# A change to a kernel

A Trainium2 kernel in raw Bass. Each change is traced through the code before it is run; then its result is given, and at the end why.

## The reference

~~~python
import numpy as np
import jax
import jax.numpy as jnp
def _softmax(x, axis=-1):
    return jax.nn.softmax(x, axis=axis)
def _gelu(x):
    return jax.nn.gelu(x, approximate=True)
def _silu(x):
    return jax.nn.silu(x)
def _sigmoid(x):
    return jax.nn.sigmoid(x)
def _layernorm(x, axis=-1, eps=1e-05):
    m = jnp.mean(x, axis=axis, keepdims=True)
    v = jnp.var(x, axis=axis, keepdims=True)
    return (x - m) / jnp.sqrt(v + eps)
def _scatter_add(tgt, idx, src, axis=0):
    return tgt.at[idx].add(src)
def _segment_sum(src, seg, n):
    return jax.ops.segment_sum(src, seg, n)
kernel_name = 'mk_adj_preln_d1_adj_r2_a017d9'
def setup_inputs(seed: int=0):
    np.random.seed(seed)
    _w = jnp.asarray
    def _rec_inputs():
        import jax
        import jax.numpy as jnp
        _gk = jax.random.key(seed)
        x = -0.0002928 + 1 * jax.random.normal(jax.random.fold_in(_gk, 1), (8192, 256), jnp.float32)
        _w = (1.0 + jnp.arange(8192, dtype=jnp.float32)) ** (-0.5)
        _w = _w / _w.mean()
        _pij = jnp.clip(0.000244141 * _w[:, None] * _w[None, :], 0.0, 1.0)
        _a = jax.random.uniform(jax.random.fold_in(_gk, 2), (8192, 8192)) < _pij
        _a = jnp.logical_or(_a, jnp.eye(8192, dtype=bool))
        _af = _a.astype(jnp.float32)
        _af = _af * jax.random.uniform(jax.random.fold_in(_gk, 3), (8192, 8192), jnp.float32, 0.05, 1)
        adj = _af
        return (x, adj)
    x, adj = _rec_inputs()
    def _L0_gnn_setup():
        import jax, jax.numpy as jnp
        import numpy as np
        EPS = 1e-08
        key = jax.random.key(seed)
        k1, k2, k3, k4 = jax.random.split(key, 4)
        N, IN, OUT = (4096, 256, 256)
        x = jax.random.normal(k1, (N, IN), dtype=jnp.float32)
        adj = jax.random.uniform(k2, (N, N), dtype=jnp.float32)
        W = jax.random.normal(k3, (OUT, IN), dtype=jnp.float32) * (1.0 / np.sqrt(IN))
        b = jax.random.normal(k4, (OUT,), dtype=jnp.float32) * 0.01
        return {'x': x, 'adj': adj, 'W': W, 'b': b}
    _L0_gnn_all = _L0_gnn_setup()
    _L0_gnn_in = {k: v for k, v in _L0_gnn_all.items() if k in ('W', 'b')}
    del _L0_gnn_all
    return {'x': x, 'adj': adj, 'L0_gnn_W': _L0_gnn_in['W'], 'L0_gnn_b': _L0_gnn_in['b']}
def reference(x, adj, L0_gnn_W, L0_gnn_b):
    import jax
    import jax.numpy as jnp
    def _L0_gnn_ref(x, adj, W, b):
        import jax, jax.numpy as jnp
        import numpy as np
        EPS = 1e-08
        deg = adj.sum(axis=1)
        dis = (deg + EPS) ** (-0.5)
        a_norm = dis[:, None] * adj * dis[None, :]
        h = a_norm @ x
        return h @ W.T + b
    h = jnp.maximum(_layernorm(x, axis=-1), 0.0)
    x = x + _L0_gnn_ref(h, adj, L0_gnn_W, L0_gnn_b)
    return x
_drawn_inputs = setup_inputs
def setup_inputs(seed=0):
    import zlib
    import numpy as np
    out = dict(_drawn_inputs(seed))
    spreads = {}
    factors = {'L0_gnn_b': 7.393}
    for name, (base, spread) in spreads.items():
        noise = np.random.default_rng([zlib.crc32(name.encode()), seed]).standard_normal(out[name].shape)
        drawn = base * np.exp(spread * noise) if base else spread * noise
        out[name] = jnp.asarray(drawn.astype(out[name].dtype))
    for name, factor in factors.items():
        out[name] = (out[name] * factor).astype(out[name].dtype)
    return out
~~~

## The kernel

This version passes the check below.

~~~python
from contextlib import ExitStack
import concourse.bass as bass
from concourse import mybir
F32 = mybir.dt.float32
F32R = mybir.dt.float32r
ALU = mybir.AluOpType
ACT = mybir.ActivationFunctionType
AX_X = mybir.AxisListType.X
LN_EPS = 1e-5
DEG_EPS = 1e-8
def gnn_block_kernel(nc, x, adj, W, b, out, part_dram):
    N, FD = x.shape
    T = 128
    B = 32
    Q = T // B
    S = 4
    UC = 1024
    RUN = UC // Q
    M = UC // T
    NC = N // UC
    HC = 2
    G = S * HC
    NQ = N // (S * T)
    QP = NQ // NC
    FH = FD // T
    ACT_SUMS = 3
    assert QP == 2 and FH == 2 and NC == 8 and M == HC * 4
    L_UNITS = QP * NC * (NC - 1) // 2
    UNITS = L_UNITS + QP * NC * (NC + 1) // 2
    L_TURNS = NQ - QP
    FIRST_M = NC
    D_UNITS = NC + QP * NC * (NC - 1) // 2
    def counted(eng, name, start):
        reg = eng.alloc_register(name)
        eng.reg_mov(reg, start)
        return reg
    adj_rows = adj.rearrange("(r p) c -> p r c", p=T)
    adj_blocks = adj.rearrange("(r b i) (c a l) -> r c a i b l", b=Q, i=B, a=Q, l=RUN)
    x_rows = x.rearrange("(r p) f -> p r f", p=T)
    x_cols = x.rearrange("(c a m j) f -> c a j m f", a=Q, m=M, j=B)
    out_rows = out.rearrange("(r p) f -> p r f", p=T)
    with ExitStack() as ctx:
        def sb(name, shape, dt=F32):
            return ctx.enter_context(nc.sbuf_tensor(name, shape, dt))
        def pb(name, shape):
            return ctx.enter_context(nc.psum_tensor(name, shape, F32))
        def sem(name):
            return ctx.enter_context(nc.semaphore(name))
        hs = sb("hs", [T, NC * M, 2 * FD], F32R)
        mt = sb("mt", [T, S, UC])
        dt_ = sb("dt_", [T, S, UC])
        tt = sb("tt", [T, 2, UC])
        hi = sb("hi", [T, 4, 4 * T], F32R)
        lo = sb("lo", [T, 4, 4 * T], F32R)
        lsum = sb("lsum", [T, QP, S * Q * NC])
        dsum = sb("dsum", [T, QP, S * NC])
        z = sb("z", [T, QP, S * Q])
        dq = sb("dq", [T, QP, S])
        nx = sb("nx", [T, M, FD])
        part = sb("part", [T, S, FD])
        b_bc = sb("b_bc", [T, FD])
        w_sb = sb("w_sb", [T, FH, FD])
        wT = sb("wT", [T, FH, FD])
        totT = sb("totT", [T, FH, T])
        ident = sb("ident", [T, T])
        same = sb("same", [T, T])
        zeros = sb("zeros", [T, T], F32R)
        stats = sb("stats", [T, M, 6])
        mv = sb("mv", [T, M, 2])
        vare = sb("vare", [T, M])
        rstd = sb("rstd", [T, M])
        dege = sb("dege", [T, QP * S * Q])
        disq = sb("disq", [T, QP * S * Q])
        mhalf = sb("mhalf", [T, QP * S * Q])
        disx = sb("disx", [T, M])
        dis = sb("dis", [T, NQ * S])
        tot = dt_[:, 0, :].rearrange("p (s f) -> p s f", s=S)
        xb = dt_[:, 1, :].rearrange("p (s f) -> p s f", s=S)
        acc = [pb(f"acc{s}", [T, 512]) for s in range(S)]
        fin_t = pb("fin_t", [T, 512])
        fin_o = pb("fin_o", [T, 512])
        deg_ps = pb("deg_ps", [T, 512])
        m_loaded = [sem(f"m_loaded{s}") for s in range(S)]
        p0_loaded = [sem(f"p0_loaded{s}") for s in range(S)]
        d_loaded = [sem(f"d_loaded{s}") for s in range(S)]
        tt_ready = sem("tt_ready")
        hi_ready = sem("hi_ready")
        lo_ready = sem("lo_ready")
        pieces_used = sem("pieces_used")
        m_summed = sem("m_summed")
        m_summed_dve = sem("m_summed_dve")
        p0_summed = sem("p0_summed")
        d_summed = sem("d_summed")
        quad_summed = sem("quad_summed")
        dsum_clear = sem("dsum_clear")
        z_ready = sem("z_ready")
        spread_ready = sem("spread_ready")
        dege_ready = sem("dege_ready")
        disq_ready = sem("disq_ready")
        disx_ready = sem("disx_ready")
        dis_ready = sem("dis_ready")
        nx_loaded = sem("nx_loaded")
        stats_done = sem("stats_done")
        mv_done = sem("mv_done")
        vare_ready = sem("vare_ready")
        rstd_ready = sem("rstd_ready")
        nx_scaled = sem("nx_scaled")
        nx_ready = sem("nx_ready")
        hs_hi = sem("hs_hi")
        hs_ready = sem("hs_ready")
        half_read = sem("half_read")
        acc_read = sem("acc_read")
        part_stored = sem("part_stored")
        zero_stored = sem("zero_stored")
        tot_loaded = sem("tot_loaded")
        tot_used = sem("tot_used")
        totT_ready = sem("totT_ready")
        fin_ready = sem("fin_ready")
        xb_loaded = sem("xb_loaded")
        xb_ready = sem("xb_ready")
        o_ready = sem("o_ready")
        o_stored = sem("o_stored")
        w_loaded = sem("w_loaded")
        b_loaded = sem("b_loaded")
        wT_psum = sem("wT_psum")
        wT_ready = sem("wT_ready")
        ident_ready = sem("ident_ready")
        same_ready = sem("same_ready")
        fills_ready = sem("fills_ready")
        SAME_STEPS = 2 * Q
        FILLS = 5
        block = ctx.enter_context(nc.Block())
        @block.sync
        def _(sp):
            def load_p0(R, c, t, s):
                if t > 0:
                    sp.wait_ge(p0_summed, (t - 1) * S + s + 1)
                sp.dma_start(mt[:, s, :], adj_rows[:, R * S + s, c * UC:(c + 1) * UC]).then_inc(p0_loaded[s], 16)
            def load_m(R, c, u1, s, summed=True):
                src = adj_blocks[bass.ds(R * S + s, 1), bass.ds(c, 1)].rearrange("r c a i b l -> (r c a) i b l")
                sp.compute_val(src.offset * 4)
                if u1 is None:
                    sp.wait_ge(p0_summed, (FIRST_M - 1) * S + s + 1)
                else:
                    turned = sp.compute_val(u1 * S + (s + 1))
                    sums = sp.compute_val(u1 * ACT_SUMS + (s + 1))
                    sums_dve = sp.compute_val(u1 + 1)
                    sp.wait_ge(tt_ready, turned)
                    if summed and s < ACT_SUMS:
                        sp.wait_ge(m_summed, sums)
                    elif summed:
                        sp.wait_ge(m_summed_dve, sums_dve)
                for b_ in range(Q):
                    sp.dma_start(mt[:, s, b_ * RUN:(b_ + 1) * RUN], src[:, :, b_, :]).then_inc(m_loaded[s], 16)
            def load_d(R, c, d1, s):
                src = adj_rows[:, bass.ds(R * S + s, 1), bass.ds(c * UC, UC)]
                sp.compute_val(src.offset * 4)
                if d1 is not None:
                    sp.wait_ge(d_summed, d1 * S + (s + 1))
                sp.dma_start(dt_[:, s:s + 1, :], src).then_inc(d_loaded[s], 16)
            def both(R, i, u1, d1):
                for s in range(S):
                    load_m(R, i, u1, s)
                    load_d(R, NC - 1 - i, d1, s)
            u_reg = counted(sp, "sp_u", 0)
            d_reg = counted(sp, "sp_d", NC - 1)
            def loop_both(R, first, end):
                with sp.Fori(first, end) as i:
                    both(R, i, sp.snap(u_reg), sp.snap(d_reg))
                    sp.reg_add(u_reg, u_reg, 1)
                    sp.reg_add(d_reg, d_reg, 1)
            def loop_only_d(R, first, end):
                with sp.Fori(first, end) as i:
                    for s in range(S):
                        load_d(R, NC - 1 - i, sp.snap(d_reg), s)
                    sp.reg_add(d_reg, d_reg, 1)
            def loop_only_m(R, first, end, summed=True):
                with sp.Fori(first, end) as c:
                    for s in range(S):
                        load_m(R, c, sp.snap(u_reg), s, summed)
                    sp.reg_add(u_reg, u_reg, 1)
            for R in range(QP):
                for i in range(NC // 2):
                    t = R * (NC // 2) + i
                    for s in range(S):
                        load_d(R, NC - 1 - i, t - 1 if t > 0 else None, s)
                        load_p0(R, i, t, s)
            both(QP, 0, None, NC - 1)
            sp.reg_add(d_reg, d_reg, 1)
            loop_only_d(QP, 1, NC - 1)
            loop_both(QP + 1, 0, 1)
            loop_only_d(QP + 1, 1, NC - 1)
            with sp.Fori(2, NC // 2) as P:
                with sp.Fori(0, QP) as h:
                    loop_both(P * QP + h, 0, P)
                    loop_only_d(P * QP + h, P, NC - P)
            with sp.Fori(0, QP) as h:
                loop_both(NC // 2 * QP + h, 0, NC // 2)
            with sp.Fori(NC // 2 + 1, NC) as P:
                with sp.Fori(0, QP) as h:
                    loop_both(P * QP + h, 0, NC - P)
                    loop_only_m(P * QP + h, NC - P, P)
            for s in range(S):
                load_m(0, 0, L_UNITS - 1, s)
            sp.reg_mov(u_reg, L_UNITS)
            loop_only_m(0, 1, NC, summed=False)
            loop_only_m(1, 0, NC, summed=False)
            with sp.Fori(1, NC) as P:
                with sp.Fori(0, QP) as h:
                    loop_only_m(P * QP + h, P, NC, summed=False)
        @block.tensor
        def _(pe):
            def products(u, c, k):
                s, half = k // HC, k % HC
                pe.wait_ge(lo_ready, u * G + (k + 1))
                for j in range(4):
                    tile = c * M + (half * 4 + j)
                    pe.matmul(acc[s][:, :], hi[:, k % 4, j * T:(j + 1) * T], hs[:, bass.ds(tile, 1), :],
                              start=False, stop=True, skip_group_check=True)
                    last = pe.matmul(acc[s][:, 0:FD], lo[:, k % 4, j * T:(j + 1) * T], hs[:, bass.ds(tile, 1), 0:FD],
                                     start=False, stop=True, skip_group_check=True)
                last.then_inc(pieces_used, 1)
            def clear(turn, s):
                if not (isinstance(turn, int) and turn == 0):
                    pe.wait_ge(acc_read, (turn - 1) * S + (s + 1))
                pe.matmul(acc[s][:, 0:2], zeros[:, :], zeros[:, 0:2], start=True, stop=True, skip_group_check=True)
            def spread(P):
                pe.wait_ge(z_ready, (P + 1) * (QP * Q))
                pe.matmul(deg_ps[:, 0:QP * S * Q], same[:, :], z[:, :, :], start=True, stop=True
                          ).then_inc(spread_ready, 1)
            def turn_total(n, s):
                pe.wait_ge(acc_read, (n + L_TURNS) * S + (s + 1))
                for f in range(FH):
                    last = pe.transpose(fin_t[:, f * T:(f + 1) * T], tot[:, s, f * T:(f + 1) * T], ident[:, :])
                last.then_inc(tot_used, 1)
            def times_w(n, s):
                pe.wait_ge(totT_ready, n * S + (s + 1))
                if not (isinstance(n, int) and n == 0 and s == 0):
                    pe.wait_ge(o_ready, n * S + s)
                for f in range(FH):
                    last = pe.matmul(fin_o[:, 0:FD], totT[:, f, :], wT[:, f, :], start=(f == 0), stop=(f == FH - 1))
                last.then_inc(fin_ready, 1)
            def unit(u, c, turn=None, finish=None, spreads=None, new_h=False):
                if new_h:
                    pe.wait_ge(hs_ready, (c + 1) * M)
                for k in range(G):
                    if turn is not None and k % HC == 0:
                        clear(turn, k // HC)
                    products(u, c, k)
                    if spreads is not None and k == 0:
                        spread(spreads)
                    if finish is not None:
                        if 2 <= k <= 5:
                            times_w(finish, k - 2)
                        if 1 <= k <= 4:
                            turn_total(finish, k - 1)
            pe.wait_ge(ident_ready, 2)
            pe.wait_ge(same_ready, SAME_STEPS)
            pe.wait_ge(fills_ready, FILLS)
            pe.wait_ge(w_loaded, 16)
            for f in range(FH):
                for o in range(FH):
                    last = pe.transpose(fin_t[:, (f * FH + o) * T:(f * FH + o + 1) * T],
                                        w_sb[:, o, f * T:(f + 1) * T], ident[:, :])
            last.then_inc(wT_psum, 1)
            pe.wait_ge(wT_ready, 1)
            spread(0)
            for h in range(QP):
                unit(h, 0, turn=h, new_h=True)
            u_reg = counted(pe, "pe_u", QP)
            def next_unit(c, **kw):
                unit(pe.snap(u_reg), c, **kw)
                pe.reg_add(u_reg, u_reg, 1)
            def loop_units(first, end, new_h=False):
                with pe.Fori(first, end) as c:
                    next_unit(c, new_h=new_h)
            with pe.Fori(2, NC) as P:
                for h in range(QP):
                    next_unit(0, turn=P * QP + (h - QP), spreads=P - 1 if h == 0 else None)
                    loop_units(1, P, new_h=True)
            unit(L_UNITS, 0, turn=L_TURNS, spreads=NC - 1)
            pe.reg_mov(u_reg, L_UNITS + 1)
            loop_units(1, NC, new_h=True)
            next_unit(0, turn=L_TURNS + 1, finish=0)
            loop_units(1, NC)
            with pe.Fori(1, NC - 1) as P:
                for h in range(QP):
                    next_unit(P, turn=P * QP + (h + L_TURNS), finish=P * QP + (h - 1))
                    loop_units(P + 1, NC)
            for h in range(QP):
                R = NQ - QP + h
                unit(UNITS - QP + h, NC - 1, turn=L_TURNS + R, finish=R - 1)
            for s in range(S):
                turn_total(NQ - 1, s)
                times_w(NQ - 1, s)
        @block.scalar
        def _(act):
            def upper(u, k):
                g = u * G + k
                s, half = k // HC, k % HC
                if half == 0:
                    act.wait_ge(tt_ready, u * S + (s + 1))
                if not (isinstance(u, int) and u == 0 and k < 4):
                    act.wait_ge(pieces_used, g - 3)
                nc.scalar.activation(hi[:, k % 4, :], tt[:, s % 2, half * 4 * T:(half + 1) * 4 * T], ACT.Copy
                                     ).then_inc(hi_ready, 1)
            def sum_m(h, c, s):
                for b_ in range(Q):
                    at = bass.ds((s * Q + b_) * NC + c, 1)
                    last = nc.scalar.activation(mt[:, s, b_ * RUN:(b_ + 1) * RUN], mt[:, s, b_ * RUN:(b_ + 1) * RUN], ACT.Copy,
                                                accum_out=lsum[:, h, at])
                last.then_inc(m_summed, 1)
            def sum_d(h, i, d, s):
                act.wait_ge(d_loaded[s], (d + 1) * 16)
                at = bass.ds(s * NC + (NC - 1) - i, 1)
                nc.scalar.activation(dt_[:, s, :], dt_[:, s, :], ACT.Copy, accum_out=dsum[:, h, at]
                                     ).then_inc(d_summed, 1)
            def relu(P):
                act.wait_ge(nx_scaled, (P + 1) * M)
                nc.scalar.activation(nx[:, :, :], nx[:, :, :], ACT.Relu).then_inc(nx_ready, 1)
            def hs_upper(P, m):
                if m == 0:
                    act.wait_ge(disx_ready, (P + 1) * Q)
                    act.wait_ge(nx_ready, P + 1)
                nc.scalar.activation(hs[:, bass.ds(P * M + m, 1), 0:FD], nx[:, m:m + 1, :], ACT.Copy,
                                     scale=disx[:, m:m + 1]).then_inc(hs_hi, 1)
            def copy_total(n, s):
                act.wait_ge(tot_used, n * S + (s + 1))
                if not (isinstance(n, int) and n == 0 and s == 0):
                    act.wait_ge(fin_ready, n * S + s)
                nc.scalar.activation(totT[:, :, :], fin_t[:, 0:FD], ACT.Copy).then_inc(totT_ready, 1)
            HS_AFTER = {4: (0, 1, 2), 5: (3, 4, 5), 6: (6, 7)}
            def unit(u, h=None, c=None, i=None, d=None, finish=None, builds=None, norms=None):
                for k in range(G):
                    upper(u, k)
                    if builds is not None:
                        for m in HS_AFTER.get(k, ()):
                            hs_upper(builds, m)
                    if finish is not None and 3 <= k <= 6:
                        copy_total(finish, k - 3)
                    if k % HC == HC - 1:
                        s = k // HC
                        if c is not None and s < ACT_SUMS:
                            sum_m(h, c, s)
                        if d is not None:
                            sum_d(h, i, d, s)
                if norms is not None:
                    relu(norms)
            u_reg = counted(act, "act_u", QP)
            d_reg = counted(act, "act_d", NC)
            def next_both(h, i, u=None, **kw):
                unit(act.snap(u_reg) if u is None else u, h=h, c=i, i=i, d=act.snap(d_reg), **kw)
                if u is None:
                    act.reg_add(u_reg, u_reg, 1)
                act.reg_add(d_reg, d_reg, 1)
            def loop_both(h, first, end):
                with act.Fori(first, end) as i:
                    next_both(h, i)
            def loop_only_d(h, first, end):
                with act.Fori(first, end) as i:
                    for s in range(S):
                        sum_d(h, i, act.snap(d_reg), s)
                    act.reg_add(d_reg, d_reg, 1)
            def loop_only_m(first, end, h=None):
                with act.Fori(first, end) as c:
                    unit(act.snap(u_reg), h=h, c=c if h is not None else None)
                    act.reg_add(u_reg, u_reg, 1)
            def sums_free(R):
                act.wait_ge(dsum_clear, R - 1)
            act.wait_ge(fills_ready, FILLS)
            for h in range(QP):
                for i in range(NC // 2):
                    for s in range(S):
                        sum_d(h, i, h * (NC // 2) + i, s)
                if h == 0:
                    relu(0)
                    act.wait_ge(wT_psum, 1)
                    nc.scalar.activation(wT[:, :, :], fin_t[:, :], ACT.Copy).then_inc(wT_ready, 1)
            for m in range(M):
                hs_upper(0, m)
            for h in range(QP):
                sums_free(QP + h)
                next_both(h, 0, u=h, norms=1 if h == 1 else None)
                loop_only_d(h, 1, NC - 1)
            with act.Fori(2, NC // 2) as P:
                for h in range(QP):
                    sums_free(P * QP + h)
                    next_both(h, 0, builds=P - 1 if h == 0 else None, norms=P if h == 1 else None)
                    loop_both(h, 1, P)
                    loop_only_d(h, P, NC - P)
            P = NC // 2
            for h in range(QP):
                sums_free(P * QP + h)
                next_both(h, 0, builds=P - 1 if h == 0 else None, norms=P if h == 1 else None)
                loop_both(h, 1, P)
            with act.Fori(NC // 2 + 1, NC - 1) as P:
                for h in range(QP):
                    sums_free(P * QP + h)
                    next_both(h, 0, builds=P - 1 if h == 0 else None, norms=P if h == 1 else None)
                    loop_both(h, 1, NC - P)
                    loop_only_m(NC - P, P, h)
            P = NC - 1
            for h in range(QP):
                sums_free(P * QP + h)
                next_both(h, 0, builds=P - 1 if h == 0 else None, norms=P if h == 1 else None)
                loop_only_m(1, P, h)
            unit(L_UNITS, builds=NC - 1)
            act.reg_mov(u_reg, L_UNITS + 1)
            def next_unit(**kw):
                unit(act.snap(u_reg), **kw)
                act.reg_add(u_reg, u_reg, 1)
            loop_only_m(1, NC)
            next_unit(finish=0)
            loop_only_m(1, NC)
            with act.Fori(1, NC - 1) as P:
                for h in range(QP):
                    next_unit(finish=P * QP + (h - 1))
                    loop_only_m(P + 1, NC)
            for h in range(QP):
                unit(UNITS - QP + h, finish=NQ - QP + h - 1)
            for s in range(S):
                copy_total(NQ - 1, s)
        @block.vector
        def _(dve):
            def turn_slot(u, s):
                dve.wait_ge(m_loaded[s], (u + 1) * (16 * Q))
                nc.vector.transpose(tt[:, s % 2, :].rearrange("p (m b i) -> p b m i", m=M, b=Q),
                                    mt[:, s, :].rearrange("p (b m j) -> p b m j", b=Q, m=M)).then_inc(tt_ready, 1)
            def lower(u, k):
                s, half = k // HC, k % HC
                dve.wait_ge(hi_ready, u * G + (k + 1))
                nc.vector.tensor_tensor(lo[:, k % 4, :], tt[:, s % 2, half * 4 * T:(half + 1) * 4 * T],
                                        hi[:, k % 4, :].bitcast(F32), ALU.subtract).then_inc(lo_ready, 1)
            def sum_m(h, c, s):
                nc.vector.tensor_reduce(
                    lsum[:, h, :].rearrange("p (s c) -> p s c", c=NC)[:, s * Q:(s + 1) * Q, bass.ds(c, 1)],
                    mt[:, s, :].rearrange("p (b l) -> p b l", b=Q), AX_X, ALU.add).then_inc(m_summed_dve, 1)
            def read_acc(turn, u, s, dst, other):
                dve.wait_ge(pieces_used, u * G + HC * (s + 1))
                if other is None:
                    step = nc.vector.tensor_copy(dst, acc[s][:, FD:2 * FD])
                else:
                    step = nc.vector.tensor_tensor(dst, acc[s][:, FD:2 * FD], other, ALU.add)
                step.then_inc(half_read, 1)
                dve.wait_ge(half_read, turn * S + (s + 1))
                nc.vector.tensor_tensor(dst, acc[s][:, 0:FD], dst, ALU.add).then_inc(acc_read, 1)
            def spill(turn, u, s):
                if not (isinstance(turn, int) and turn == 0):
                    dve.wait_ge(part_stored, turn * 16)
                read_acc(turn, u, s, part[:, s, :], None)
            def full(n, u, s):
                dve.wait_ge(tot_loaded, (n + 1) * 16)
                read_acc(n + L_TURNS, u, s, tot[:, s, :], tot[:, s, :])
            def output(n, s):
                dve.wait_ge(fin_ready, n * S + (s + 1))
                dve.wait_ge(xb_ready, n + 1)
                nc.vector.scalar_tensor_tensor(out=xb[:, s, :], in0=fin_o[:, 0:FD],
                                               scalar=dis[:, bass.ds(n * S + s, 1)], in1=xb[:, s, :],
                                               op0=ALU.mult, op1=ALU.add).then_inc(o_ready, 1)
            def quad_sums(R, h, u, d):
                dve.wait_ge(d_summed, d * S)
                if u is not None:
                    dve.wait_ge(m_summed, u * ACT_SUMS)
                    dve.wait_ge(m_summed_dve, u)
                nc.vector.tensor_reduce(z[:, h, :], lsum[:, h, :].rearrange("p (s c) -> p s c", c=NC),
                                        AX_X, ALU.add).then_inc(quad_summed, 1)
                nc.vector.tensor_reduce(dq[:, h, :], dsum[:, h, :].rearrange("p (s c) -> p s c", c=NC),
                                        AX_X, ALU.add).then_inc(quad_summed, 1)
                dve.wait_ge(quad_summed, (R + 1) * 2)
                for b_ in range(Q):
                    p = slice(b_ * B, (b_ + 1) * B)
                    zb = z[p, h, :].rearrange("p (s b) -> p s b", b=Q)[:, :, b_]
                    nc.vector.tensor_tensor(zb, zb, dq[p, h, :], ALU.add).then_inc(z_ready, 1)
                nc.vector.memset(dsum[:, h, :], 0.0).then_inc(dsum_clear, 1)
            def x_stats(P, ms):
                for m in ms:
                    if m == 0:
                        dve.wait_ge(nx_loaded, (P + 1) * (16 * Q))
                    nc.vector.bn_stats(stats[:, m, :], nx[:, m, :]).then_inc(stats_done, 1)
            def x_aggr(P):
                for m in range(M):
                    nc.vector.bn_aggr(mv[:, m, :], stats[:, m, :]).then_inc(mv_done, 1)
            def x_var(P):
                dve.wait_ge(mv_done, (P + 1) * M)
                nc.vector.tensor_scalar(vare[:, :], mv[:, :, 1], LN_EPS, None, ALU.add).then_inc(vare_ready, 1)
            def x_scale(P, ms):
                for m in ms:
                    if m == 0:
                        dve.wait_ge(rstd_ready, P + 1)
                    nc.vector.tensor_scalar(nx[:, m, :], nx[:, m, :], mv[:, m, 0:1], rstd[:, m:m + 1],
                                            ALU.subtract, ALU.mult).then_inc(nx_scaled, 1)
            def deg_eps(P):
                dve.wait_ge(spread_ready, P + 1)
                nc.vector.tensor_scalar(dege[:, :], deg_ps[:, 0:QP * S * Q], DEG_EPS, None, ALU.add
                                        ).then_inc(dege_ready, 1)
            def place_dis(P):
                dve.wait_ge(disq_ready, P + 1)
                for a in range(Q):
                    p = slice(a * B, (a + 1) * B)
                    nc.vector.tensor_copy(disx[p, :], disq[p, a * M:(a + 1) * M]).then_inc(disx_ready, 1)
                for b_ in range(Q):
                    p = slice(b_ * B, (b_ + 1) * B)
                    nc.vector.tensor_copy(dis[p, bass.ds(P * (QP * S), QP * S)],
                                          disq[p, :].rearrange("p (r b) -> p r b", b=Q)[:, :, b_]
                                          ).then_inc(dis_ready, 1)
            def hs_lower(P, ms):
                for m in ms:
                    dve.wait_ge(hs_hi, P * M + (m + 1))
                    tile = bass.ds(P * M + m, 1)
                    nc.vector.scalar_tensor_tensor(out=hs[:, tile, FD:2 * FD], in0=nx[:, m:m + 1, :],
                                                   scalar=disx[:, m:m + 1], in1=hs[:, tile, 0:FD].bitcast(F32),
                                                   op0=ALU.mult, op1=ALU.subtract).then_inc(hs_ready, 1)
            READ_AT = [0, 1, 2, 4]
            HS_AFTER = {5: (0, 1, 2), 6: (3, 4, 5), 7: (6, 7)}
            def unit(u, h=None, c=None, spills=None, finish=None, builds=None, norms=None, ends=False):
                for k in range(G):
                    if k in READ_AT:
                        s = READ_AT.index(k)
                        if spills is not None:
                            spill(spills, u - 1, s)
                        if finish is not None:
                            full(finish, u - 1, s)
                    if norms is not None and k == 2:
                        dve.wait_ge(stats_done, (norms + 1) * M)
                    lower(u, k)
                    if norms is not None and 5 <= k <= 6:
                        x_scale(norms, range((k - 5) * M // 2, (k - 4) * M // 2))
                    if k % HC == 0 and not (ends and k + HC == G):
                        if not (isinstance(u, int) and u == 0 and k == 0):
                            dve.wait_ge(lo_ready, u * G + k)
                        turn_slot(u, k // HC + 1) if k + HC < G else turn_slot(u + 1, 0)
                    if c is not None and k == G - 2:
                        sum_m(h, c, S - 1)
                    if norms is not None:
                        if k < 2:
                            x_stats(norms, range(k * M // 2, (k + 1) * M // 2))
                        if k == 2:
                            x_aggr(norms)
                        if k == 3:
                            x_var(norms)
                    if builds is not None:
                        if k == 2:
                            deg_eps(builds)
                        if k == 3:
                            place_dis(builds)
                        hs_lower(builds, HS_AFTER.get(k, ()))
                    if finish is not None and k >= 4:
                        output(finish, k - 4)
            u_reg = counted(dve, "dve_u", QP)
            d_reg = counted(dve, "dve_d", NC + QP * (NC - 1))
            def next_unit(**kw):
                unit(dve.snap(u_reg), **kw)
                dve.reg_add(u_reg, u_reg, 1)
            def loop_units(first, end, h=None):
                with dve.Fori(first, end) as c:
                    next_unit(h=h, c=c if h is not None else None)
            dve.wait_ge(fills_ready, FILLS)
            for h in range(QP):
                for i in range(NC // 2):
                    for s in range(S):
                        t = h * (NC // 2) + i
                        dve.wait_ge(p0_loaded[s], (t + 1) * 16)
                        nc.vector.tensor_reduce(dsum[:, h, s * NC + i:s * NC + i + 1], mt[:, s, :], AX_X, ALU.add
                                                ).then_inc(p0_summed, 1)
                if h == 0:
                    x_stats(0, range(M))
                    dve.wait_ge(stats_done, M)
                    x_aggr(0)
                    x_var(0)
                    x_scale(0, range(M))
                dve.wait_ge(p0_summed, (h + 1) * (NC // 2) * S)
                quad_sums(h, h, None, (h + 1) * (NC // 2))
            deg_eps(0)
            place_dis(0)
            hs_lower(0, range(M))
            turn_slot(0, 0)
            for h in range(QP):
                unit(h, h=h, c=0, spills=0 if h else None, norms=1 if h else None)
                quad_sums(QP + h, h, h + 1, NC + (NC - 1) * (h + 1))
            with dve.Fori(2, NC) as P:
                for h in range(QP):
                    next_unit(h=h, c=0, spills=P * QP + (h - QP - 1), builds=P - 1 if h == 0 else None,
                              norms=P if h == 1 else None)
                    loop_units(1, P, h)
                    with dve.Fori(P, NC) as i:
                        dve.reg_add(d_reg, d_reg, 1)
                    quad_sums(P * QP + h, h, dve.snap(u_reg), dve.snap(d_reg))
            unit(L_UNITS, spills=L_TURNS - 1, builds=NC - 1)
            dve.reg_mov(u_reg, L_UNITS + 1)
            loop_units(1, NC)
            dve.wait_ge(dis_ready, NC * Q)
            next_unit(finish=0)
            loop_units(1, NC)
            with dve.Fori(1, NC - 1) as P:
                for h in range(QP):
                    next_unit(finish=P * QP + (h - 1))
                    loop_units(P + 1, NC)
            for h in range(QP):
                unit(UNITS - QP + h, finish=NQ - QP + h - 1, ends=(h == QP - 1))
            for s in range(S):
                full(NQ - 1, UNITS - 1, s)
                output(NQ - 1, s)
        @block.gpsimd
        def _(pool):
            def load_nx(P):
                if not (isinstance(P, int) and P == 0):
                    pool.wait_ge(hs_ready, P * M)
                for a in range(Q):
                    pool.dma_start(nx[a * B:(a + 1) * B, :, :],
                                   x_cols[bass.ds(P, 1), a].rearrange("c j m f -> (c j) m f")
                                   ).then_inc(nx_loaded, 16)
            def power_var(P):
                pool.wait_ge(vare_ready, P + 1)
                nc.gpsimd.tensor_tensor(rstd[:, :], vare[:, :], mhalf[:, 0:M], ALU.pow).then_inc(rstd_ready, 1)
            def power_deg(P):
                pool.wait_ge(dege_ready, P + 1)
                nc.gpsimd.tensor_tensor(disq[:, :], dege[:, :], mhalf[:, :], ALU.pow).then_inc(disq_ready, 1)
            def store_part(R):
                pool.wait_ge(acc_read, (R - (QP - 1)) * S)
                pool.dma_start(part_dram[:, bass.ds(R * S, S), :], part[:, :, :]).then_inc(part_stored, 16)
            def load_last(n):
                if not (isinstance(n, int) and n == 0):
                    pool.wait_ge(tot_used, n * S)
                    pool.wait_ge(o_stored, n * 16)
                pool.dma_start(tot, part_dram[:, bass.ds(n * S, S), :]).then_inc(tot_loaded, 16)
                pool.dma_start(xb, x_rows[:, bass.ds(n * S, S), :]).then_inc(xb_loaded, 16)
                pool.wait_ge(xb_loaded, (n + 1) * 16)
                nc.gpsimd.tensor_tensor(xb, xb, b_bc[:, :].rearrange("p (s f) -> p s f", s=1).to_broadcast([T, S, FD]),
                                        ALU.add).then_inc(xb_ready, 1)
            def store_out(n):
                pool.wait_ge(o_ready, (n + 1) * S)
                if isinstance(n, int):
                    rows = n * S
                else:
                    pool.reg_add(out_reg, out_reg, S)
                    rows = pool.snap(out_reg, min_val=S, max_val=(NQ - 1) * S)
                pool.dma_start(out_rows[:, bass.ds(rows, S), :], xb).then_inc(o_stored, 16)
            load_nx(0)
            pool.dma_start(w_sb[:, :, :], W.rearrange("(q p) f -> p q f", p=T)).then_inc(w_loaded, 16)
            pool.dma_start(b_bc[:, :], b.partition_broadcast(T)).then_inc(b_loaded, 16)
            nc.gpsimd.memset(lsum[:, :, :], 0.0).then_inc(fills_ready, 1)
            nc.gpsimd.memset(dsum[:, :, :], 0.0).then_inc(fills_ready, 1)
            nc.gpsimd.memset(mhalf[:, :], -0.5).then_inc(fills_ready, 1)
            nc.gpsimd.memset(zeros[:, :].bitcast(F32), 0.0).then_inc(fills_ready, 1)
            nc.gpsimd.memset(part[:, :, :], 0.0).then_inc(fills_ready, 1)
            nc.gpsimd.memset(ident[:, :], 0.0).then_inc(ident_ready, 1)
            nc.gpsimd.memset(same[:, :], 0.0).then_inc(same_ready, 1)
            pool.wait_ge(ident_ready, 1)
            nc.gpsimd.affine_select(out=ident[:, :], in_=ident[:, :], compare_op=ALU.not_equal, fill=1.0, base=0,
                                    pattern=[[-1, T]], channel_multiplier=1).then_inc(ident_ready, 1)
            for n, off in enumerate(range(-(Q - 1), Q)):
                pool.wait_ge(same_ready, n + 1)
                nc.gpsimd.affine_select(out=same[:, :], in_=same[:, :], compare_op=ALU.not_equal, fill=1.0,
                                        base=off * B, pattern=[[-1, T]], channel_multiplier=1
                                        ).then_inc(same_ready, 1)
            pool.wait_ge(fills_ready, FILLS)
            for R in range(QP):
                pool.dma_start(part_dram[:, R * S:(R + 1) * S, :], part[:, :, :]).then_inc(zero_stored, 16)
            pool.wait_ge(zero_stored, 16 * QP)
            power_var(0)
            power_deg(0)
            load_nx(1)
            power_var(1)
            store_part(QP)
            with pool.Fori(2, NC) as P:
                power_deg(P - 1)
                store_part(P * QP - 1)
                load_nx(P)
                power_var(P)
                store_part(P * QP)
            power_deg(NC - 1)
            store_part(NQ - 1)
            pool.wait_ge(part_stored, 16 * (NQ - QP))
            pool.wait_ge(b_loaded, 16)
            pool.wait_ge(d_summed, D_UNITS * S)
            load_last(0)
            store_out(0)
            out_reg = counted(pool, "pool_out", 0)
            with pool.Fori(1, NQ) as n:
                load_last(n)
                store_out(n)
            pool.wait_ge(o_stored, 16 * NQ)
_INS = ["x", "adj", "L0_gnn_W", "L0_gnn_b"]
def kernel(**inputs):
    import numpy as _np
    import concourse.bacc as _bacc
    from concourse import mybir as _mybir
    from concourse.bass_utils import run_bass_kernel_spmd as _run
    nc = _bacc.Bacc("TRN2", target_bir_lowering=False, num_devices=1)
    arrays, args = {}, []
    for name in _INS:
        a = _np.ascontiguousarray(inputs[name])
        arrays[f"in_{name}_dram"] = a
        args.append(nc.dram_tensor(f"in_{name}_dram", a.shape, _mybir.dt.from_np(a.dtype), kind="ExternalInput").ap())
    shape = inputs["x"].shape
    out = nc.dram_tensor("out_0_dram", shape, _mybir.dt.float32, kind="ExternalOutput").ap()
    part = nc.dram_tensor("part_dram", (128, shape[0] // 128, shape[1]), _mybir.dt.float32, kind="Internal").ap()
    gnn_block_kernel(nc, *args, out, part)
    r = _run(nc, [arrays], core_ids=[0])
    return r.results[0]["out_0_dram"]
~~~

## The check

Each version is built for the chip and then run in the instruction-level simulator with its race detector on. The run must end, and the outputs must be finite and agree with the reference within bounds. A version can fail by a data race, a semaphore race, a deadlock, NaN or inf, wrong values, a read of memory that it has not written, or a refusal by the build. The simulator fills memory that was never written with NaN and refuses most reads of bytes that still belong to an earlier tile.

## Change 1, to the kernel above

~~~diff
--- before.py
+++ after.py
@@ -14,6 +14,7 @@
     B = 32
     Q = T // B
     S = 4
+    V = 2
     UC = 1024
     RUN = UC // Q
     M = UC // T
@@ -35,7 +36,7 @@
         eng.reg_mov(reg, start)
         return reg
     adj_rows = adj.rearrange("(r p) c -> p r c", p=T)
-    adj_blocks = adj.rearrange("(r b i) (c a l) -> r c a i b l", b=Q, i=B, a=Q, l=RUN)
+    adj_blocks = adj.rearrange("(r i) (c a l) -> a i r c l", i=B, a=Q, l=RUN)
     x_rows = x.rearrange("(r p) f -> p r f", p=T)
     x_cols = x.rearrange("(c a m j) f -> c a j m f", a=Q, m=M, j=B)
     out_rows = out.rearrange("(r p) f -> p r f", p=T)
@@ -76,11 +77,12 @@
         dis = sb("dis", [T, NQ * S])
         tot = dt_[:, 0, :].rearrange("p (s f) -> p s f", s=S)
         xb = dt_[:, 1, :].rearrange("p (s f) -> p s f", s=S)
+        res = dt_[:, 2, :].rearrange("p (s f) -> p s f", s=S)
         acc = [pb(f"acc{s}", [T, 512]) for s in range(S)]
         fin_t = pb("fin_t", [T, 512])
         fin_o = pb("fin_o", [T, 512])
         deg_ps = pb("deg_ps", [T, 512])
-        m_loaded = [sem(f"m_loaded{s}") for s in range(S)]
+        m_loaded = [sem(f"m_loaded{v}") for v in range(S // V)]
         p0_loaded = [sem(f"p0_loaded{s}") for s in range(S)]
         d_loaded = [sem(f"d_loaded{s}") for s in range(S)]
         tt_ready = sem("tt_ready")
@@ -108,7 +110,6 @@
         nx_ready = sem("nx_ready")
         hs_hi = sem("hs_hi")
         hs_ready = sem("hs_ready")
-        half_read = sem("half_read")
         acc_read = sem("acc_read")
         part_stored = sem("part_stored")
         zero_stored = sem("zero_stored")
@@ -118,6 +119,7 @@
         fin_ready = sem("fin_ready")
         xb_loaded = sem("xb_loaded")
         xb_ready = sem("xb_ready")
+        res_ready = sem("res_ready")
         o_ready = sem("o_ready")
         o_stored = sem("o_stored")
         w_loaded = sem("w_loaded")
@@ -136,22 +138,24 @@
                 if t > 0:
                     sp.wait_ge(p0_summed, (t - 1) * S + s + 1)
                 sp.dma_start(mt[:, s, :], adj_rows[:, R * S + s, c * UC:(c + 1) * UC]).then_inc(p0_loaded[s], 16)
-            def load_m(R, c, u1, s, summed=True):
-                src = adj_blocks[bass.ds(R * S + s, 1), bass.ds(c, 1)].rearrange("r c a i b l -> (r c a) i b l")
-                sp.compute_val(src.offset * 4)
+            def load_m(R, c, u1, v, summed=True):
+                src = [adj_blocks[a, :, bass.ds((R * S + v * V) * Q, V * Q), bass.ds(c, 1), :] for a in range(Q)]
+                for a in range(Q):
+                    sp.compute_val(src[a].offset * 4)
                 if u1 is None:
-                    sp.wait_ge(p0_summed, (FIRST_M - 1) * S + s + 1)
+                    sp.wait_ge(p0_summed, (FIRST_M - 1) * S + (v + 1) * V)
                 else:
-                    turned = sp.compute_val(u1 * S + (s + 1))
-                    sums = sp.compute_val(u1 * ACT_SUMS + (s + 1))
+                    turned = sp.compute_val(u1 * S + (v + 1) * V)
+                    sums = sp.compute_val(u1 * ACT_SUMS + min((v + 1) * V, ACT_SUMS))
                     sums_dve = sp.compute_val(u1 + 1)
                     sp.wait_ge(tt_ready, turned)
-                    if summed and s < ACT_SUMS:
+                    if summed:
                         sp.wait_ge(m_summed, sums)
-                    elif summed:
-                        sp.wait_ge(m_summed_dve, sums_dve)
-                for b_ in range(Q):
-                    sp.dma_start(mt[:, s, b_ * RUN:(b_ + 1) * RUN], src[:, :, b_, :]).then_inc(m_loaded[s], 16)
+                        if v == 1:
+                            sp.wait_ge(m_summed_dve, sums_dve)
+                for a in range(Q):
+                    sp.dma_start(mt[a * B:(a + 1) * B, v * V:(v + 1) * V, :].rearrange("i s (b l) -> i (s b) l", b=Q),
+                                 src[a].rearrange("i r c l -> i (r c) l")).then_inc(m_loaded[v], 16)
             def load_d(R, c, d1, s):
                 src = adj_rows[:, bass.ds(R * S + s, 1), bass.ds(c * UC, UC)]
                 sp.compute_val(src.offset * 4)
@@ -159,9 +163,10 @@
                     sp.wait_ge(d_summed, d1 * S + (s + 1))
                 sp.dma_start(dt_[:, s:s + 1, :], src).then_inc(d_loaded[s], 16)
             def both(R, i, u1, d1):
-                for s in range(S):
-                    load_m(R, i, u1, s)
-                    load_d(R, NC - 1 - i, d1, s)
+                for v in range(S // V):
+                    load_m(R, i, u1, v)
+                    for s in range(v * V, (v + 1) * V):
+                        load_d(R, NC - 1 - i, d1, s)
             u_reg = counted(sp, "sp_u", 0)
             d_reg = counted(sp, "sp_d", NC - 1)
             def loop_both(R, first, end):
@@ -176,8 +181,8 @@
                     sp.reg_add(d_reg, d_reg, 1)
             def loop_only_m(R, first, end, summed=True):
                 with sp.Fori(first, end) as c:
-                    for s in range(S):
-                        load_m(R, c, sp.snap(u_reg), s, summed)
+                    for v in range(S // V):
+                        load_m(R, c, sp.snap(u_reg), v, summed)
                     sp.reg_add(u_reg, u_reg, 1)
             for R in range(QP):
                 for i in range(NC // 2):
@@ -200,8 +205,8 @@
                 with sp.Fori(0, QP) as h:
                     loop_both(P * QP + h, 0, NC - P)
                     loop_only_m(P * QP + h, NC - P, P)
-            for s in range(S):
-                load_m(0, 0, L_UNITS - 1, s)
+            for v in range(S // V):
+                load_m(0, 0, L_UNITS - 1, v)
             sp.reg_mov(u_reg, L_UNITS)
             loop_only_m(0, 1, NC, summed=False)
             loop_only_m(1, 0, NC, summed=False)
@@ -215,8 +220,10 @@
                 pe.wait_ge(lo_ready, u * G + (k + 1))
                 for j in range(4):
                     tile = c * M + (half * 4 + j)
-                    pe.matmul(acc[s][:, :], hi[:, k % 4, j * T:(j + 1) * T], hs[:, bass.ds(tile, 1), :],
-                              start=False, stop=True, skip_group_check=True)
+                    for half_h in (0, 1):
+                        pe.matmul(acc[s][:, 0:FD], hi[:, k % 4, j * T:(j + 1) * T],
+                                  hs[:, bass.ds(tile, 1), half_h * FD:(half_h + 1) * FD],
+                                  start=False, stop=True, skip_group_check=True)
                     last = pe.matmul(acc[s][:, 0:FD], lo[:, k % 4, j * T:(j + 1) * T], hs[:, bass.ds(tile, 1), 0:FD],
                                      start=False, stop=True, skip_group_check=True)
                 last.then_inc(pieces_used, 1)
@@ -235,8 +242,6 @@
                 last.then_inc(tot_used, 1)
             def times_w(n, s):
                 pe.wait_ge(totT_ready, n * S + (s + 1))
-                if not (isinstance(n, int) and n == 0 and s == 0):
-                    pe.wait_ge(o_ready, n * S + s)
                 for f in range(FH):
                     last = pe.matmul(fin_o[:, 0:FD], totT[:, f, :], wT[:, f, :], start=(f == 0), stop=(f == FH - 1))
                 last.then_inc(fin_ready, 1)
@@ -326,9 +331,11 @@
                                      scale=disx[:, m:m + 1]).then_inc(hs_hi, 1)
             def copy_total(n, s):
                 act.wait_ge(tot_used, n * S + (s + 1))
-                if not (isinstance(n, int) and n == 0 and s == 0):
-                    act.wait_ge(fin_ready, n * S + s)
                 nc.scalar.activation(totT[:, :, :], fin_t[:, 0:FD], ACT.Copy).then_inc(totT_ready, 1)
+            def scale_rows(n, s):
+                act.wait_ge(fin_ready, n * S + (s + 1))
+                nc.scalar.activation(res[:, s, :], fin_o[:, 0:FD], ACT.Copy, scale=dis[:, bass.ds(n * S + s, 1)]
+                                     ).then_inc(res_ready, 1)
             HS_AFTER = {4: (0, 1, 2), 5: (3, 4, 5), 6: (6, 7)}
             def unit(u, h=None, c=None, i=None, d=None, finish=None, builds=None, norms=None):
                 for k in range(G):
@@ -337,7 +344,11 @@
                         for m in HS_AFTER.get(k, ()):
                             hs_upper(builds, m)
                     if finish is not None and 3 <= k <= 6:
+                        if k > 3:
+                            scale_rows(finish, k - 4)
                         copy_total(finish, k - 3)
+                    if finish is not None and k == 7:
+                        scale_rows(finish, S - 1)
                     if k % HC == HC - 1:
                         s = k // HC
                         if c is not None and s < ACT_SUMS:
@@ -420,10 +431,12 @@
                 unit(UNITS - QP + h, finish=NQ - QP + h - 1)
             for s in range(S):
                 copy_total(NQ - 1, s)
+                scale_rows(NQ - 1, s)
         @block.vector
         def _(dve):
             def turn_slot(u, s):
-                dve.wait_ge(m_loaded[s], (u + 1) * (16 * Q))
+                if s % V == 0:
+                    dve.wait_ge(m_loaded[s // V], (u + 1) * (16 * Q))
                 nc.vector.transpose(tt[:, s % 2, :].rearrange("p (m b i) -> p b m i", m=M, b=Q),
                                     mt[:, s, :].rearrange("p (b m j) -> p b m j", b=Q, m=M)).then_inc(tt_ready, 1)
             def lower(u, k):
@@ -438,12 +451,9 @@
             def read_acc(turn, u, s, dst, other):
                 dve.wait_ge(pieces_used, u * G + HC * (s + 1))
                 if other is None:
-                    step = nc.vector.tensor_copy(dst, acc[s][:, FD:2 * FD])
+                    nc.vector.tensor_copy(dst, acc[s][:, 0:FD]).then_inc(acc_read, 1)
                 else:
-                    step = nc.vector.tensor_tensor(dst, acc[s][:, FD:2 * FD], other, ALU.add)
-                step.then_inc(half_read, 1)
-                dve.wait_ge(half_read, turn * S + (s + 1))
-                nc.vector.tensor_tensor(dst, acc[s][:, 0:FD], dst, ALU.add).then_inc(acc_read, 1)
+                    nc.vector.tensor_tensor(dst, acc[s][:, 0:FD], other, ALU.add).then_inc(acc_read, 1)
             def spill(turn, u, s):
                 if not (isinstance(turn, int) and turn == 0):
                     dve.wait_ge(part_stored, turn * 16)
@@ -451,12 +461,6 @@
             def full(n, u, s):
                 dve.wait_ge(tot_loaded, (n + 1) * 16)
                 read_acc(n + L_TURNS, u, s, tot[:, s, :], tot[:, s, :])
-            def output(n, s):
-                dve.wait_ge(fin_ready, n * S + (s + 1))
-                dve.wait_ge(xb_ready, n + 1)
-                nc.vector.scalar_tensor_tensor(out=xb[:, s, :], in0=fin_o[:, 0:FD],
-                                               scalar=dis[:, bass.ds(n * S + s, 1)], in1=xb[:, s, :],
-                                               op0=ALU.mult, op1=ALU.add).then_inc(o_ready, 1)
             def quad_sums(R, h, u, d):
                 dve.wait_ge(d_summed, d * S)
                 if u is not None:
@@ -544,8 +548,6 @@
                         if k == 3:
                             place_dis(builds)
                         hs_lower(builds, HS_AFTER.get(k, ()))
-                    if finish is not None and k >= 4:
-                        output(finish, k - 4)
             u_reg = counted(dve, "dve_u", QP)
             d_reg = counted(dve, "dve_d", NC + QP * (NC - 1))
             def next_unit(**kw):
@@ -599,7 +601,6 @@
                 unit(UNITS - QP + h, finish=NQ - QP + h - 1, ends=(h == QP - 1))
             for s in range(S):
                 full(NQ - 1, UNITS - 1, s)
-                output(NQ - 1, s)
         @block.gpsimd
         def _(pool):
             def load_nx(P):
@@ -628,7 +629,9 @@
                 nc.gpsimd.tensor_tensor(xb, xb, b_bc[:, :].rearrange("p (s f) -> p s f", s=1).to_broadcast([T, S, FD]),
                                         ALU.add).then_inc(xb_ready, 1)
             def store_out(n):
-                pool.wait_ge(o_ready, (n + 1) * S)
+                pool.wait_ge(res_ready, n * S + S)
+                nc.gpsimd.tensor_tensor(xb, xb, res, ALU.add).then_inc(o_ready, 1)
+                pool.wait_ge(o_ready, n + 1)
                 if isinstance(n, int):
                     rows = n * S
                 else:
~~~

### Trace

1. The hunks, in order.
   - `V = 2`; `adj_blocks` becomes `a i r c l`, with r in blocks of 32 rows.
   - `res` is a view of `dt_` slot 2. `m_loaded` shrinks to two semaphores, `half_read` goes, `res_ready` comes.
   - `load_m` handles a pair of slots v, with four DMAs of 32 partitions; the SP loops follow.
   - `products` sends both halves of `hs` into `acc[s][:, 0:FD]`.
   - `times_w` loses its `o_ready` wait, `copy_total` its `fin_ready` wait.
   - ACT gains `scale_rows`: `fin_o` times `dis` into `res`.
   - `turn_slot` waits only for even s; `read_acc` is one instruction; DVE `output` goes, with its waits on `fin_ready` and `xb_ready`.
   - Pool `store_out` waits `res_ready`, adds `res` into `xb`, then waits `o_ready` at `n + 1`.

2. Layout of `load_m`. The old element at partition a*32+i, slot s, column b*256+l was row (R*4+s)*128 + b*32 + i, column c*1024 + a*256 + l. The new row block is (R*4 + 2v)*4 + q with q = 0..7, so q = (s-2v)*4 + b and the row is the same. The destination `i (s b) l` is [32, 8, 256]: s steps 1024, b steps 256, and these merge evenly. The last trip, R=63 and v=1, takes blocks 248+4*... in full (63*4+2)*4 = 1016. Are there that many? N/32 = 256 for N = 8192, so R must be checked: NQ = 8192/512 = 16, R ends at 15, and (60+2)*4 = 248 through 255. In bounds.

3. Counts on `m_loaded[v]`: four DMAs at 16 give 64 per unit, and the wait is (u+1)*64. Could two units' increments mix? Unit u+1's loads wait `tt_ready` >= u*4+2 (v=0) or u*4+4 (v=1), and those transposes follow the wait for unit u. For the first unit the wait is `p0_summed` >= 28+2 or 28+4, the last P0 trip. Sums: v=0 waits `m_summed` at 3*u1+2, v=1 at 3*u1+3 and `m_summed_dve` at u1+1. All readers of both slots are covered. Odd s needs no wait of its own, as DVE already waited for the pair.

4. Does pairing the loads deadlock? DVE in unit u at k=6 runs `turn_slot(u + 1, 0)`, before its `sum_m`. That needs SP's v=0 load, which needs `tt_ready` u*4+2 (k=0) and ACT's sum of slot 1 (k=3). ACT reaches k=3 with `pieces_used` at u*8 and D loads issued after this unit's v=0 load. The v=1 load needs DVE's `sum_m` of unit u, and its consumer is `turn_slot(u+1, 2)`, later. SP's D loads before the next v=0 load wait only on earlier ACT sums. `relu` needs `x_scale`, placed before the turn at k=6. No cycle.

5. Accumulation. `clear` opens the bank with start=True over columns 0:2, after which the other bits are clear. The first product overwrites columns 2:256 and adds onto zero in 0:2; the remaining products add. hi*hs_hi + hi*hs_lo + lo*hs_hi is the former sum of the two halves. `read_acc` waits `pieces_used` u*8+2(s+1), and the next `clear` waits `acc_read`. In `full`, `dst` equals `other`, read and written by one instruction. The lost `half_read` wait guarded a second instruction that no longer exists.

6. `fin_o` and `totT` without their waits. ACT order at k=4 is `scale_rows(n,0)`, then `copy_total(n,1)`. The first waits `fin_ready` n*4+1, so `times_w(n,0)` has finished with `totT` before it is overwritten. PE's `times_w(n,1)` waits `totT_ready` n*4+2, raised after the read of `fin_o`; the Trainium skill calls ScalarE a strict FIFO, and the kernel's `last.then_inc(m_summed, 1)` rests on the same engine order. At n+1, s=0, the k=7 `scale_rows(n, 3)` precedes. The tail alternates copy and scale. Closed. Cycle check: PE at k=2 needs ACT's k=3 copy, ACT at k=4 needs PE's k=2 product, PE at k=5 needs ACT's k=6, ACT at k=7 needs PE's k=5. `pieces_used` waits of g-3 allow each.

7. Who writes `dis` before ACT reads it? DVE's `place_dis`. The kept `dve.wait_ge(dis_ready, NC * Q)` precedes `full(0, ...)`, which raises `acc_read`, then PE, then `fin_ready`. Ordered. A [T,1] scale operand suits ACTIVATE.

8. `res` over `dt_` slot 2: the last D use is ordered through Pool's `wait_ge(d_summed, 64*4)`, `tot_loaded`, `acc_read` and `fin_ready`. Rewriting for n+1: `scale_rows(n+1, 0)` depends on `tot_loaded` n+2, issued after Pool waited `o_ready` n+1, which follows the read of `res`. Ordered.

9. Pool on `xb`. In `load_last(0)`: `wait_ge(xb_loaded, 16)`, then `tensor_tensor(xb, xb, b_bc...)` with `.then_inc(xb_ready, 1)`. Then `store_out(0)`: `wait_ge(res_ready, 4)`, then `tensor_tensor(xb, xb, res, ALU.add)`. The second reads and overwrites all of what the first writes. What waits for the first to complete? The only `xb_ready` wait stood in the deleted `output`; now none exists. Does `res_ready` imply it? Its chain is `fin_ready`, `totT_ready`, `tot_used`, `acc_read`, `tot_loaded`; the tot DMA is issued before the bias add, and nothing in the chain depends on that add. The same holds for n = 8 and n = 15.

10. Does Pool's queue order close it? The Trainium skill (GPSIMD) says completion does not hold back the next Pool instruction; it names stale bytes where another core wrote the partition. Here each core handles its own partitions, so silicon may well be right. The pair still has no completion edge. The kernel places such an edge at its other dependent same-engine pairs: `pool.wait_ge(ident_ready, 1)` and `same_ready` between in-place selects, `nx_ready` on ACT, `quad_summed` and `mv_done` on DVE. A detector working from completion edges finds write then read on `xb` unordered.

11. Remaining waits: `o_ready` rises once per n and is awaited at n+1, `o_stored` at 16 per n. Both agree.

12. Weighing: loads, accumulation, PSUM reuse and `dis` close. What stays open is Pool's bias add against its residual add on `xb`, present at every n regardless of schedule. Values would probably be right, so the expected first failure is a race report; the doubt is whether the detector accepts in-order Pool instructions.

Verdict before the run: it fails with a data race (chance of passing: 22 in 100).

### Result

The version failed with a data race.

~~~text
RaceCondition: Single-core race (core 0)
READ(dt_) without proper synchronization with prior op WRITE(dt_) which is Pool instruction #89, but this READ is only synchronized with Pool instructions through #85.
Prior Instruction I-9612 :  PL TensorTensor wait:S[xb_loaded]>=16 out=[dt.float32@dt__set+1024:[[4096, 128], [1, 1024]]] in=[dt.float32@dt__set+1024:[[4096, 128], [1, 1024]], dt.float32@b_bc_set:[[256, 128], [0, 4], [1, 256]]] op=AluOpType.add  update:S[xb_ready]++1
Current Instruction I-9614 :  PL TensorTensor wait:S[res_ready]>=4 out=[dt.float32@dt__set+1024:[[4096, 128], [1, 1024]]] in=[dt.float32@dt__set+1024:[[4096, 128], [1, 1024]], dt.float32@dt__set+2048:[[4096, 128], [1, 1024]]] op=AluOpType.add  update:S[o_ready]++1
~~~

## Trying a fix

Steps 9 and 10 found this. Pool #89, I-9612, is the bias add that raises `xb_ready`; I-9614 is the residual add, whose `res_ready` >= 4 covers Pool only through #85. `store_out` must itself wait for `xb_ready` before it reads `xb`.

~~~diff
--- before.py
+++ after.py
@@ -630,4 +630,5 @@
                                         ALU.add).then_inc(xb_ready, 1)
             def store_out(n):
+                pool.wait_ge(xb_ready, n + 1)
                 pool.wait_ge(res_ready, n * S + S)
                 nc.gpsimd.tensor_tensor(xb, xb, res, ALU.add).then_inc(o_ready, 1)
~~~

The bias add raises `xb_ready` once per n, and `load_last(n)` issues it before `store_out(n)`, so `n + 1` is reachable without any other engine and covers both the read and the overwrite of `xb`. The same line serves n = 0 and the loop. The remaining risk is a second fault that the report hid, such as the PSUM reuse of `fin_o` or the later trips; their orders appear closed, so a pass is likely. Chance of passing: 86 in 100.

The patched version passed the check.

The run confirms that one completion wait closes the reported race and that no later fault stops the simulated run; the patched version was not run on a chip. The patch cures the fault: it adds only the missing order between two dependent adds, and the change stays whole. All it gives up is any overlap of those two adds on Pool. The check asks for no other mend.

## Why change 1 failed

The rule, from the message, is that Pool program order does not count as completion for the checker. Before the change, the wait on `xb_ready` in DVE's `output` protected `xb`.

A chip would probably be unharmed (not run): both adds start at the same partition, so each Q7 core reads what it wrote. The Trainium skill's GPSIMD page warns of stale bytes in partitions that a different core wrote.

The trace in hindsight. Step 9 decided it. Step 10 weighed the rule, and step 12 left open whether the checker accepts in-order Pool instructions; the message settles that it does not.

Step 2 began with "R=63 and v=1" and 1016; R ends at 15 and the first block is 248, as the same step then found.

Step 10 overstates with "at its other dependent same-engine pairs": the chained matmuls into `acc[s]` follow one another with no wait between them.

The patched version, which adds only the wait, supports steps 3 to 8 on loads, accumulation, PSUM reuse, `dis` and `res` in the simulator; it does not settle them for the chip.

To carry over. When an add moves from one engine to the engine that produced its input, look for the completion wait deleted with the old code, and check whether any remaining semaphore chain really passes through the producer. For Pool, the checker does not take queue order as that edge.
